# A change to a kernel

A Trainium2 kernel in raw Bass. Each change is traced through the code before it is run; then its result is given, and at the end why.

## The inputs

From the reference program:

~~~python
kernel_name = 'mk_seq_preln_d1_jaxref_r4_6215c9'
~~~

The reference program's inputs, by name, type and shape:

~~~text
L0_attn_x: float32 [8, 1024, 256]
L0_attn_in_proj_w: float32 [1024, 256]
L0_attn_conv_w: float32 [512, 512, 4]
L0_attn_conv_b: float32 [512]
L0_attn_dt_w: float32 [512, 512]
L0_attn_dt_b: float32 [512]
L0_attn_A_log: float32 [512, 16]
L0_attn_D: float32 [512]
L0_attn_B_w: float32 [16, 512]
L0_attn_C_w: float32 [16, 512]
L0_attn_out_w: float32 [256, 512]
L0_ffn_gate_w: float32 [8, 256]
L0_ffn_w_gate: float32 [8, 256, 352]
L0_ffn_w_up: float32 [8, 256, 352]
L0_ffn_w_down: float32 [8, 352, 256]
L0_ffn_sw_gate: float32 [256, 352]
L0_ffn_sw_up: float32 [256, 352]
L0_ffn_sw_down: float32 [352, 256]
L0_ffn_shared_gate_w: float32 [1, 256]
~~~

## The kernel

This version passes the check below. Parts that the changes do not touch are left out, as marked.

~~~python
from contextlib import ExitStack
import concourse.bass as bass
from concourse import mybir
F32 = mybir.dt.float32
F32R = mybir.dt.float32r
I32 = mybir.dt.int32
U32 = mybir.dt.uint32
ALU = mybir.AluOpType
ACT = mybir.ActivationFunctionType
AX = mybir.AxisListType
BATCH, SEQ, DM = 8, 1024, 256
DI, NS, TAPS = 512, 16, 4
EXPERTS, HID = 8, 352
TOK = BATCH * SEQ
P = 128
TC = 256
CHUNKS = TOK // TC
PER_SEQ = SEQ // TC
NT = TC // P
KM = DM // P
KD = DI // P
FFNS = EXPERTS + 1
# ... lines 23 to 26 left out
TILE = TC
CAP = TOK + TILE
TILES = TOK * PICKS // TILE + EXPERTS
XG_ROWS = EXPERTS * CAP + TILE
OUT_ROWS = TOK + TILE
HALO = TAPS - 1
NEAR = 4
PIECES = NS // NEAR
THRING = 2 * HB
VRING = 8
RING = 4
V_BANKS = 3
MUL_LEAD, DECAY_LEAD = 5, 3
PASSES = [(0, 0), (0, 1), (1, 0)]
BY_POOL = [0, 2, 4, 6, 8, 10, 12]
# ... lines 42 to 45 left out
EVACS, PROJ_USES, POST_USES = 4, 8, 6
HEAD = 1
class Chunk:
    def __init__(self, quad, pos):
        self.quad, self.pos = quad, pos
        self.par = pos % 2
        self.pair = quad * 2 + pos // 2
        self.index = quad * 4 + pos
    def plus(self, n):
        k = self.pos + n
        return Chunk(self.quad + k // 4, k % 4)
    def fixed(self):
        return isinstance(self.index, int)
def wait(eng, sem, value):
    if not isinstance(value, int) or value > 0:
        eng.wait_ge(sem, value)
# ... lines 62 to 64 left out
def pool_products(n):
    return sum(1 for m in BY_POOL if m < n)
# ... lines 67 to 70 left out
def build(nc, x, wx, wconv, wz, wdt, wbc, wout, conv_b, dt_b, d_skip, a_log, wgate, wgu, wd, out):
# ... lines 72 to 74 left out
    b_scratch = nc.dram_tensor("b_scratch", [2, 2 * NS, TC], F32, kind="Internal").ap()
    ctx = ExitStack()
    with ctx:
        def sb(name, shape, dt=F32):
            return ctx.enter_context(nc.sbuf_tensor(name, shape, dt))
        def sem(name):
            return ctx.enter_context(nc.semaphore(name))
# ... lines 82 to 85 left out
        w_dt = sb("w_dt", [P, KD, DI])
        w_bc = sb("w_bc", [P, KD, 2 * NS])
        w_out = sb("w_out", [P, KD, DM])
        w_rt = sb("w_rt", [P, KM, FFNS])
        ident = sb("ident", [P, P])
        diag_d = sb("diag_d", [P, KD, P])
        vec = sb("vec", [P, 3, KD])
        a_raw = sb("a_raw", [P, KD, NS])
        a_exp = sb("a_exp", [P, KD, NS])
        neg_a = sb("neg_a", [P, KD, NS])
# ... lines 96 to 104 left out
        iota_i = sb("iota_i", [P, EXPERTS], I32)
# ... lines 106 to 110 left out
        iota_f = sb("iota_f", [P, EXPERTS])
        halo_zero = sb("halo_zero", [P, KM, HALO])
# ... lines 113 to 118 left out
        xnT = [sb(f"xnT{i}", [P, KM, HALO + TC], F32R) for i in range(2)]
        uT = [sb(f"uT{i}", [P, KD, TC]) for i in range(2)]
        b_row = sb("b_row", [2 * NS, TC])
        dtu = sb("dtu", [P, KD, TC])
        zs = [sb(f"zs{i}", [P, NT, DI]) for i in range(2)]
        y_tok = sb("y_tok", [P, NT, DI])
        b_all = [sb(f"b_all{i}", [P, NEAR, TC]) for i in range(2)]
        c_all = [sb(f"c_all{i}", [P, NEAR, TC]) for i in range(PIECES)]
        room = sb("room", [P, VRING + RING + 2, KD, TC])
        v = [room[:, i, :, :] for i in range(VRING)]
        da = [room[:, VRING + i, :, :] for i in range(RING)]
        dt = [room[:, VRING + RING + i, :, :] for i in range(2)]
        carry = sb("carry", [P, NS, KD])
        yT = sb("yT", [P, KD, TC])
# ... lines 133 to 135 left out
        o_var = sb("o_var", [P, NT])
        o_rstd = sb("o_rstd", [P, NT])
# ... lines 138 to 144 stand in the diff
        r_den = sb("r_den", [P, 2, NT])
        w_sh = [sb(f"w_sh{i}", [P, NT]) for i in range(2)]
        hot = sb("hot", [P, PICKS, NT, EXPERTS])
        picked = sb("picked", [P, PICKS, NT, EXPERTS])
# ... lines 149 to 152 left out
        base = sb("base", [P, EXPERTS])
        first_row = sb("first_row", [P, EXPERTS])
        n_tok = sb("n_tok", [P, EXPERTS])
        n_tiles = sb("n_tiles", [P, EXPERTS])
        n_incl = sb("n_incl", [P, EXPERTS])
# ... lines 158 to 161 left out
        tab_zero = sb("tab_zero", [P, EXPERTS], I32)
        parts = [("t_gu", KM, 2 * HID), ("t_dn", HB, DM), ("xt", NT, ROW), ("xtT", KM, TILE), ("yt", NT, DM)]
        assert max(2 * sum(k * n for _, k, n in parts), KD * (TAPS * DI + DM) + KM * DI) <= (VRING + RING + 2) * KD * TC
# ... lines 165 to 181 left out
        hid = sb("hid", [P, THRING, TC])
        banks = [ctx.enter_context(nc.psum_tensor(f"bank{i}", [P, 512], F32)) for i in range(8)]
        tr_bank, pr_bank, o_bank, v_bank = banks[0:2], banks[2:4], banks[4], banks[5:8]
        def gu_bank(c, u, tiled):
            return v_bank[(c.par + u) % 2] if tiled else pr_bank[1] if u == 1 else o_bank
        def dn_bank(tiled):
            return v_bank[2] if tiled else pr_bank[0]
# ... lines 189 to 203 left out
        b_written = sem("b_written")
        b_loaded = [sem(f"b_loaded{i}") for i in range(2)]
# ... lines 206 to 212 stand in the diff
        xn_ready = sem("xn_ready")
        pr_ready = sem("pr_ready")
        halo_done = sem("halo_done")
        xn_low = sem("xn_low")
        evac = sem("evac")
        b_ready = sem("b_ready")
        zt_ready = sem("zt_ready")
        zs_done = sem("zs_done")
        sig_ready = sem("sig_ready")
# ... lines 222 to 227 left out
        half_ready = sem("half_ready")
# ... lines 229 to 240 left out
        lg_done = sem("lg_done")
# ... lines 242 to 245 left out
        r_exp_ready = sem("r_exp_ready")
# ... lines 247 to 267 left out
        sp_settled = sem("sp_settled")
        RSTD_STEPS = 4
# ... lines 270 to 277 stand in the diff
            return c.index * len(BY_POOL) + pool_products(n), (c.index * dve_products(NS) + dve_products(n)) * 2
        def kept(c, n):
# ... lines 280 to 290 stand in the diff
            body.start()
            c0 = Chunk(0, 0)
            body(c0, None, c0.plus(1), c0.plus(2))
            for n in range(1, 4):
                c = c0.plus(n)
                body(c, c.plus(-1), c.plus(1), c.plus(2))
            for n in range(4, CHUNKS - 4):
                c = c0.plus(n)
                body(c, c.plus(-1), c.plus(1), c.plus(2))
            for n in range(CHUNKS - 4, CHUNKS + 1):
                c = c0.plus(n)
                body(c if n < CHUNKS else None, c.plus(-1), c.plus(1) if n + 1 < CHUNKS else None,
                     c.plus(2) if n + 2 < CHUNKS else None)
            body.before_tiles()
            for pos in range(4):
                body.tile(Chunk(0, pos), False)
            for t in range(4, TILES):
                body.tile(c0.plus(t), t == TILES - 1)
        def counted(t):
            return Chunk(t.quad + CHUNKS // 4, t.pos)
        def late_of(post):
            return None if not post or (post.fixed() and post.index == 0) else post.plus(-1)
        LAST = Chunk(0, 0).plus(CHUNKS - 1)
# ... lines 314 to 318 left out
        def _(sp):
            def sp_wait(sem_, value):
                wait(sp, sem_, value)
                sp.sem_inc(sp_settled, 1)
            def load_x(c):
                sp_wait(pr_ready, c.plus(-2).index * PROJ_USES + 1)
# ... lines 325 to 328 left out
            def write_b(c):
                sp_wait(b_ready, c.index + 1)
                sp_wait(b_loaded[0], c.plus(-1).index * 32)
                sp_wait(b_loaded[1], c.plus(-1).index * 32)
                for p in range(PIECES):
                    sp_wait(c_loaded[p], c.plus(-1).index * 16)
                sp.dma_start(b_scratch[c.par, :, :], b_row[:, :]).then_inc(b_written, 16)
            def load_b(c, p):
                sp_wait(b_written, c.index * 16 + 16)
                sp_wait(v_mul, c.index * NS + NEAR * (p - 1))
# ... lines 339 to 342 left out
            def load_c(c, p):
                sp_wait(b_written, c.index * 16 + 16)
                by_pool, by_dve = products(c.plus(-1), NEAR * (p + 1))
                if BY_POOL:
                    sp_wait(pool_product, by_pool)
                sp_wait(dve_product, by_dve)
# ... lines 349 to 354 left out
            class Body(Phases):
                eng = sp
                def start(self):
# ... lines 358 to 374 left out
                    sp.dma_start(w_gu[:, :, :], wgu[EXPERTS, :, :, :]).then_inc(w_early, 16)
                    sp.dma_start(w_dn[:, :, :], wd[EXPERTS, :, :, :]).then_inc(w_early, 16)
# ... lines 377 to 398 left out
                def before_tiles(self):
                    store(LAST)
                    sp.wait_ge(tab_ready, 1)
                    for e in range(EXPERTS):
                        row = sp.value_load(tab_zero[0:1, e:e + 1], min_val=0, max_val=XG_ROWS - TILE)
                        sp.dma_start(xg_rows(row), zeros[:, :, :]).then_inc(zero_done, 16)
                    sp.wait_ge(zero_done, 16 * EXPERTS)
# ... lines 406 to 408 left out
                def load_tokens(self, t):
                    row = sp.value_load(tab[0:1, 1, bass.ds(t.index, 1)], min_val=0, max_val=XG_ROWS - TILE)
                    sp_wait(o_ready, POST_USES * CHUNKS + t.index - 1)
                    sp_wait(ids_ready, t.index - 1)
                    sp.dma_start(xt[t.par], xg_rows(row)).then_inc(xt_loaded[t.par], 16)
                def tile(self, t, last):
                    e = sp.value_load(tab[0:1, 0, bass.ds(t.index, 1)], min_val=0, max_val=EXPERTS)
# ... lines 416 to 418 left out
                    if not last:
                        self.load_tokens(t.plus(1))
# ... lines 421 to 423 left out
            def xg_rows(row):
                return xg[bass.ds(row, TILE), :].rearrange("(k p) d -> p k d", p=P)
# ... lines 426 to 429 left out
        def _(pe):
            mm = nc.tensor.matmul
            def transposes(bank, tiles):
                for n, tile in enumerate(tiles):
                    last = nc.tensor.transpose(bank[:, n * P:(n + 1) * P], tile, ident[:, :])
                return last
            def proj_norm(c):
                pe.wait_ge(xn_ready, c.index * NT + NT)
                wait(pe, zs_done, c.index * NT - 1)
                transposes(pr_bank[0], [x_in[c.par][:, k, b * P:(b + 1) * P] for b in range(KM) for k in range(NT)]) \
                    .then_inc(pr_ready, 1)
            def proj_conv(c, half, j):
                pe.wait_ge(evac, c.index * EVACS + 1)
                wait(pe, zs_done, c.index * NT)
                if half == 0 and j == 0:
                    wait(pe, h_ready, units_out(c.plus(-3), 1))
                if half == 1 and j == 0:
                    wait(pe, mix_done, c.index - 2 + HEAD)
                col = (2 * half + j) * P
                for x_part, w_part in PASSES:
                    if x_part:
                        pe.wait_ge(xn_low, c.index + 1)
                    for n, (t, b) in enumerate((t, b) for t in range(TAPS) for b in range(KM)):
                        last = mm(pr_bank[1 - half][:, j * TC:(j + 1) * TC], w_conv[w_part][:, t, b, col:col + P],
                                  xnT[x_part][:, b, t:t + TC], start=(n == 0 and (x_part, w_part) == PASSES[0]),
# ... lines 455 to 457 left out
            def proj_dt(c, half):
                pe.wait_ge(evac, c.index * EVACS + 3 + half)
                for j in range(2):
                    col = (2 * half + j) * P
                    for b in range(KD):
                        last = mm(pr_bank[half][:, j * TC:(j + 1) * TC], w_dt[:, b, col:col + P],
                                  uT[c.par][:, b, :], start=(b == 0), stop=(b == KD - 1))
                last.then_inc(pr_ready, 1)
            def proj_bc(c):
                pe.wait_ge(evac, c.index * EVACS + 3)
                for b in range(KD):
                    last = mm(pr_bank[1][0:2 * NS, 0:TC], w_bc[:, b, :], uT[c.par][:, b, :], start=(b == 0),
# ... lines 470 to 480 left out
            def skip(c):
                wait(pe, y_ready, c.index * NT)
# ... lines 483 to 486 left out
            def state_transpose(c, n):
                by_pool, by_dve = products(c, n + 1)
                if n in BY_POOL:
                    pe.wait_ge(pool_product, by_pool)
                else:
                    pe.wait_ge(dve_product, by_dve)
# ... lines 493 to 497 left out
            def post_y(c, h):
                pe.wait_ge(y_ready, c.index * NT + NT)
                wait(pe, o_free, c.index * POST_USES + h + HEAD)
                if h == 0:
                    pe.wait_ge(h_ready, units_out(c.plus(-1), 2))
# ... lines 503 to 535 left out
            def gate_up(c, u, w, xT, tiled):
# ... lines 537 to 541 left out
                elif u == 1:
                    pe.wait_ge(zs_done, (min(c.index + 3, CHUNKS) if c.fixed() else c.index + 3) * NT)
# ... lines 544 to 552 left out
            def shared_down(c):
                if c.fixed() and c.index + 4 > CHUNKS:
                    pe.wait_ge(zs_done, CHUNKS * NT)
                else:
                    pe.wait_ge(xn_low, c.index + 4)
# ... lines 558 to 568 left out
            def tile_transpose(t):
                pe.wait_ge(xt_loaded[t.par], t.pair * 16 + 16)
                pe.wait_ge(o_free, CHUNKS * POST_USES + t.index + HEAD)
                transposes(o_bank, [xt[t.par][:, k, b * P:(b + 1) * P] for b in range(KM) for k in range(NT)]) \
# ... lines 573 to 583 left out
            class Body(Phases):
                eng = pe
                def start(self):
                    pe.sem_inc(dn_ready, 1 + HEAD)
                    pe.wait_ge(x_part_loaded, 16)
                    for t in range(TAPS):
                        pe.wait_ge(tap_loaded[t], 16)
                        for b in range(KM):
                            n = t * KM + b
                            if n == TAPS * KM - 1:
# ... lines 594 to 596 left out
                                proj_norm(Chunk(0, 0))
                            for m in range(KD):
                                last = mm(banks[n][:, :], raw_x[:, m, b * P:(b + 1) * P],
                                          raw_conv[:, m, t, :], start=(m == 0), stop=(m == KD - 1))
                            last.then_inc(comp_mm, 1)
                    pe.wait_ge(comp_done, TAPS * KM)
                    pe.wait_ge(low_done, TAPS * KM)
                    pe.wait_ge(dve_const, 1)
                    pe.wait_ge(w_early, 16 * EARLY_LOADS)
                    for slot in range(NS):
                        project(Chunk(0, 0), slot)
                    proj_norm(Chunk(0, 1))
                def __call__(self, scan, post, proj, norm):
                    for slot in range(NS):
                        if slot == 0 and post:
                            state_transpose(post, NS - 2)
                            state_transpose(post, NS - 1)
# ... lines 614 to 629 left out
                            post_rank(post)
                        if proj:
                            project(proj, slot)
                        if norm and slot == 13:
                            proj_norm(norm)
                        if post:
                            for u in units_of(slot, GU_SLOT):
                                gate_up(post, u, w_gu, xn2T, False)
                def before_tiles(self):
                    shared_down(LAST)
                    tile_transpose(Chunk(0, 0))
                def tile(self, t, last):
# ... lines 642 to 645 left out
                    if not last:
                        tile_transpose(t.plus(1))
                    gate_up(c, 1, t_gu[t.par], xtT[t.par], True)
                    if not (t.fixed() and t.index == 0):
                        self.tile_down(t.plus(-1))
# ... lines 651 to 658 left out
        def _(act):
            af = nc.scalar.activation
            def decays(c, n):
                if n == 0:
                    act.wait_ge(dt_ready, c.index * NT + NT)
                wait(act, half_ready, halves(c, n - RING + 1))
# ... lines 665 to 681 stand in the diff
                af(carry[:, n, :], v[n % VRING][:, :, TC - 1], ACT.Copy).then_inc(carry_done, 1)
            def normed(dst, src, scale, shift, ready):
                for k in range(NT):
                    af(dst[:, k, 0:DM], src[:, k, :], ACT.Identity, scale=scale[:, k:k + 1],
# ... lines 686 to 689 left out
            def take_normed(c):
                act.wait_ge(pr_ready, c.index * PROJ_USES + 1)
                wait(act, xn_low, c.index)
                for part in xnT:
                    tail = part[:, :, TC:TC + HALO] if c.pos else halo_zero[:, :, :]
                    af(part[:, :, 0:HALO], tail, ACT.Copy).then_inc(halo_done, 1)
                act.wait_ge(halo_done, c.index * 2 + 2)
                af(xnT[0][:, :, HALO:HALO + TC], pr_bank[0][:, :].rearrange("p (b t) -> p b t", b=KM), ACT.Copy) \
                    .then_inc(evac, 1)
            def project(c, slot):
                done = c.index * PROJ_USES
                if slot in (2, 5):
                    h = slot // 3
                    act.wait_ge(pr_ready, done + 2 + h)
                    for j in range(2):
                        b = 2 * h + j
                        last = af(uT[c.par][:, b, :], pr_bank[1 - h][:, j * TC:(j + 1) * TC], ACT.Identity,
                                  bias=vec[:, 0, b:b + 1])
                    last.then_inc(evac, 1)
                if slot in (7, 8):
                    h = slot - 7
                    act.wait_ge(pr_ready, done + 5 + h)
                    for j in range(2):
                        b = 2 * h + j
                        block_ = pr_bank[h][:, j * TC:(j + 1) * TC]
                        last = af(block_, block_, ACT.Tanh, scale=0.5, bias=half_b[:, b:b + 1])
                    last.then_inc(sig_ready, 1)
                if slot == 6:
                    act.wait_ge(pr_ready, done + 4)
                    wait(act, b_written, c.index * 16)
                    af(b_row[:, :], pr_bank[1][0:2 * NS, 0:TC], ACT.Copy).then_inc(evac, 1)
                    act.wait_ge(evac, (c.index + 1) * EVACS)
                    act.sem_inc(b_ready, 1)
                if slot in (10, 11):
                    k = slot - 10
                    act.wait_ge(pr_ready, done + 7 + k)
                    wait(act, y_ready, c.index * NT - NT)
                    af(zs[c.par][:, k, :], pr_bank[k][:, :], ACT.Tanh, scale=0.5).then_inc(zt_ready, 1)
            def finish(c, slot):
                if slot in (1, 2):
                    h = slot - 1
                    act.wait_ge(o_ready, c.index * POST_USES + h + 1)
                    af(yT[:, 2 * h:2 * h + 2, :], o_bank[:, :].rearrange("p (b t) -> p b t", b=2), ACT.Copy) \
# ... lines 733 to 737 left out
                if slot == 7:
                    act.wait_ge(o_ready, c.index * POST_USES + 4)
                    af(xn2T[:, :, :], o_bank[:, :].rearrange("p (b t) -> p b t", b=KM), ACT.Copy).then_inc(o_free, 1)
                if slot == 10:
                    act.wait_ge(top_ready, c.index + 1)
# ... lines 743 to 749 stand in the diff
                if slot == 11:
                    wait(act, token_done, c.index)
                    af(xn2[c.par][:, :, ID_COL].bitcast(U32), token_f[:, :], ACT.Copy).then_inc(id_ready, 1)
                    act.wait_ge(id_ready, c.index + 1)
                    af(token_f[:, :], token_f[:, :], ACT.Identity, bias=chunk_col[:, 0:1]).then_inc(token_done, 1)
                if slot == 12:
                    act.wait_ge(dest_f_ready, c.index + 1)
                    af(dest[c.par][:, :], dest_f[:, :], ACT.Copy).then_inc(dest_ready, 1)
            def gate(c, u, tiled):
# ... lines 759 to 762 left out
                af(hid[0:rows, hid_slot(c, u), :], bank[0:rows, 0:TC], ACT.Tanh, scale=0.5).then_inc(th_ready, 1)
            class Body(Phases):
                eng = act
                def start(self):
                    act.wait_ge(w_small, 16 * SMALL_LOADS)
                    af(a_exp[:, :, :], a_raw[:, :, :], ACT.Exp).then_inc(a_exp_done, 1)
                    for n in range(TAPS * KM):
                        if n == TAPS:
                            norm_apply(Chunk(0, 0))
                        if n < TAPS * KM - 1:
                            act.wait_ge(comp_mm, n + 1)
                        if n == TAPS * KM - 1:
                            act.wait_ge(pool_const, 11)
                            take_normed(Chunk(0, 0))
                            act.wait_ge(comp_mm, n + 1)
                        af(w_conv[0][:, n // KM, n % KM, :], banks[n][:, :], ACT.Copy).then_inc(comp_done, 1)
                    act.wait_ge(w_early, 16 * EARLY_LOADS)
                    af(w_z[0][:, :, :], raw_z, ACT.Copy).then_inc(comp_done, 1)
                    act.wait_ge(dve_const, 3)
                    norm_apply(Chunk(0, 1))
                    for slot in range(NS):
                        project(Chunk(0, 0), slot)
                        if slot == 8:
                            decays(Chunk(0, 0), 0)
                    add_eps(Chunk(0, 0), 0, 0)
                    add_eps(Chunk(0, 0), 0, 1)
                    decays(Chunk(0, 0), 1)
                    add_eps(Chunk(0, 0), 1, 0)
                    decays(Chunk(0, 0), 2)
                    take_normed(Chunk(0, 1))
                def __call__(self, scan, post, proj, norm):
                    def ahead(n):
                        return (None, 0) if not scan else (scan, n) if n < NS else (proj, n - NS)
                    for slot in range(NS):
                        c, n = ahead(slot + DECAY_LEAD)
# ... lines 798 to 806 left out
                        if norm and slot == 4:
                            norm_apply(norm)
                        if post:
                            for u in units_of(slot, GATE_SLOT):
                                gate(post, u, False)
                        if norm and slot == 14:
                            take_normed(norm)
                        if scan and slot in BY_POOL and scan.pos != 3:
                            keep_last(scan, slot)
                        c, n = ahead(slot + 2)
                        if c:
                            add_eps(c, n, 0)
                def before_tiles(self):
                    self.turned(Chunk(0, 0))
                def turned(self, t):
                    act.wait_ge(o_ready, CHUNKS * POST_USES + t.index + 1)
                    af(xtT[t.par], o_bank[:, :].rearrange("p (b t) -> p b t", b=KM), ACT.Copy).then_inc(o_free, 1)
                def tile(self, t, last):
                    c = counted(t)
                    gate(c, 0, True)
                    if not last:
                        self.turned(t.plus(1))
                    gate(c, 1, True)
                    if not (t.fixed() and t.index == 0):
                        self.tile_out(t.plus(-1))
# ... lines 832 to 834 left out
                def tile_out(self, t):
                    act.wait_ge(dn_ready, counted(t).index + 2 + HEAD)
                    if not (t.fixed() and t.pair == 0):
                        act.wait_ge(sent[t.par], t.pair * NT * 16)
                    act.wait_ge(ids_ready, t.index + 1)
                    for k in range(NT):
                        last = af(yt[t.par][:, k, :], dn_bank(True)[:, k * DM:(k + 1) * DM], ACT.Copy,
                                  scale=wts[t.pos][:, k:k + 1])
# ... lines 843 to 847 left out
        def _(pool):
            def dt_times_u(c):
# ... lines 850 to 853 left out
                wait(pool, v_mul, c.index * NS)
# ... lines 855 to 857 left out
            def c_times_state(c, n):
                pool.wait_ge(half_ready, halves(c, n + 1))
                if c.pos != 3:
                    pool.wait_ge(carry_done, kept(c, n + 1)[0])
                pool.wait_ge(c_loaded[n // NEAR], c.index * 16 + 16)
                row = c_all[n // NEAR][:, n % NEAR:n % NEAR + 1, :].to_broadcast([P, KD, TC])
                s = v[n % VRING][:, :, :]
                nc.gpsimd.tensor_tensor(out=s, in0=s, in1=row, op=ALU.mult).then_inc(pool_product, 1)
            def b_times_dtu(c, n):
# ... lines 867 to 871 left out
                wait(pool, tr_ready, c.index * NS + n - VRING + 1)
                row = b_all[piece % 2][:, n % NEAR:n % NEAR + 1, :].to_broadcast([P, KD, TC])
# ... lines 874 to 888 left out
            def second_weight(c):
                pool.wait_ge(scat_done[c.par], c.pair * PICKS * NT * 16 + 16 + NT * 16)
                w = xn2[c.par][:, :, W_COL]
                nc.gpsimd.tensor_tensor(out=w, in0=w, in1=r_exp[:, 0, :], op=ALU.mult).then_inc(second_done, 1)
# ... lines 893 to 904 left out
            class Body(Phases):
                eng = pool
                def start(self):
                    nc.gpsimd.memset(ident[:, :], 0.0).then_inc(pool_const, 1)
# ... lines 909 to 973 left out
                def send(self, t):
# ... lines 975 to 980 left out
                    for k in range(NT):
                        nc.gpsimd.indirect_dma_start(
                            out=out[:, :], out_offset=bass.IndirectOffsetOnAxis(
                                ap=ids[t.pos][:, k:k + 1], axis=0),
# ... lines 985 to 987 left out
        def _(dve):
# ... lines 989 to 999 left out
            def stats(c, src, st, mv, step, ready, done):
                wait(dve, done, c.index * RSTD_STEPS)
# ... lines 1002 to 1007 left out
                vec_e.bn_aggr(mv[:, NT - 1, :], st[:, NT - 1, :]).then_inc(ready, 1)
            def norm_stats(c):
                dve.wait_ge(x_loaded[c.par], c.pair * 16 + 16)
                wait(dve, xn_ready, c.index * NT)
                stats(c, x_in[c.par], p_st, p_mv, Steps(norm_step, NORM_STEPS, c), p_var_ready, p_rstd_ready)
            def low_normed(c):
                dve.wait_ge(evac, c.index * EVACS + 1)
                vec_e.tensor_tensor(out=xnT[1][:, :, HALO:HALO + TC],
                                    in0=pr_bank[0][:, :].rearrange("p (b t) -> p b t", b=KM),
                                    in1=xnT[0][:, :, HALO:HALO + TC], op=ALU.subtract).then_inc(xn_low, 1)
            def proj_dt(c, h):
                dve.wait_ge(sig_ready, c.index * 2 + h + 1)
                vec_e.tensor_scalar(out=dt[c.par][:, 2 * h:2 * h + 2, :],
                                    in0=pr_bank[h][:, :].rearrange("p (j t) -> p j t", j=2),
                                    scalar1=1.0, scalar2=2.0 * DT_MIN, op0=ALU.add, op1=ALU.max) \
                    .then_inc(dt_ready, 1)
            def proj_gate(c, k):
                dve.wait_ge(zt_ready, c.index * NT + k + 1)
                g = zs[c.par][:, k, :]
                vec_e.scalar_tensor_tensor(out=g, in0=g, scalar=1.0, in1=pr_bank[k][:, :], op0=ALU.add,
                                           op1=ALU.mult).then_inc(zs_done, 1)
            def scans(c, n, flag):
                if n % 2 == 0:
                    with dve.If(flag > 0):
                        dve.wait_ge(da_ready, c.index * NS + n + 2)
                        pair = room[:, VRING + n % RING:VRING + n % RING + 2, :, :]
                        vec_e.tensor_scalar_max(pair, pair, CLIP_EXP).then_inc(clip_done, 1)
                        dve.wait_ge(clip_done, c.index * (NS // 2) + n // 2 + 1)
                        settle()
                dve.wait_ge(da_ready, c.index * NS + n + 1)
                by_pool, by_dve = kept(c.plus(-1), n + 1)
# ... lines 1039 to 1051 stand in the diff
            def c_times_state(c, n):
                dve.wait_ge(c_loaded[n // NEAR], c.index * 16 + 16)
                row = c_all[n // NEAR][:, n % NEAR:n % NEAR + 1, :].to_broadcast([P, 2, TC])
# ... lines 1055 to 1065 stand in the diff
                for k in range(NT):
                    vec_e.scalar_tensor_tensor(out=y_tok[:, k, :], in0=tr_bank[k][:, :], scalar=0.5,
                                               in1=zs[c.par][:, k, :], op0=ALU.mult, op1=ALU.mult) \
                        .then_inc(y_ready, 1)
            def finish(c, slot, step):
                if slot == 0:
                    post_gate(c)
                if slot == 4:
# ... lines 1074 to 1076 left out
                    step.did(vec_e.tensor_tensor(out=r, in0=o_bank[:, :], in1=r, op=ALU.add))
                    step.sync()
                    dve.sem_inc(o_free, 1)
# ... lines 1080 to 1092 stand in the diff
                        step.did(vec_e.max_index(top_i[:, k, :], top[:, k, :], lg[:, k, 0:EXPERTS]))
                    step.sync()
                    full = [P, PICKS, NT, EXPERTS]
                    vec_e.tensor_tensor(
                        out=hot[:, :, :, :],
                        in0=o_bank[:, NT * FFNS:NT * FFNS + EXPERTS].unsqueeze(1).unsqueeze(1).to_broadcast(full),
# ... lines 1099 to 1102 left out
                if slot == 11:
# ... lines 1104 to 1107 left out
                    for n in range(PICKS):
                        last = vec_e.tensor_tensor(
                            out=picked[:, n, :, :],
                            in0=o_bank[:, 0:NT * EXPERTS].rearrange("p (k e) -> p k e", k=NT), in1=hot[:, n, :, :],
                            op=ALU.mult)
                    step.did(last)
                    vec_e.tensor_copy(base[:, :], o_bank[:, NT * EXPERTS:(NT + 1) * EXPERTS]).then_inc(o_free, 1)
# ... lines 1115 to 1135 left out
            def tile_table():
# ... lines 1137 to 1161 left out
                did(vec_e.tensor_scalar_min(t_row[:, :], t_row[:, :], float(EXPERTS * CAP)))
                vec_e.tensor_copy(tab[:, 1, :], t_row[:, :]).then_inc(tab_ready, 1)
            class Body(Phases):
                eng = dve
                def start(self):
# ... lines 1167 to 1171 left out
                    for b in range(KD):
                        last = vec_e.tensor_scalar(out=diag_d[:, b, :], in0=ident[:, :], scalar1=vec[:, 2, b:b + 1],
# ... lines 1174 to 1184 left out
                    vec_e.reduce_max(a_max[:, 0:1], a_exp[:, :, :].rearrange("p b n -> p (b n)"), AX.X) \
                        .then_inc(dve_const, 1)
                    norm_stats(Chunk(0, 0))
                    for n in range(TAPS * KM):
                        if n == TAPS * KM - 1:
                            low_normed(Chunk(0, 0))
                            dve.wait_ge(w_early, 16 * EARLY_LOADS)
                            vec_e.tensor_scalar_mul(w_bc[:, :, 0:NS], w_bc[:, :, 0:NS], 0.5)
                        dve.wait_ge(comp_done, n + 1)
                        vec_e.tensor_tensor(out=w_conv[1][:, n // KM, n % KM, :], in0=banks[n][:, :],
                                            in1=w_conv[0][:, n // KM, n % KM, :], op=ALU.subtract) \
                            .then_inc(low_done, 1)
                    dve.wait_ge(comp_done, TAPS * KM + 1)
                    vec_e.tensor_tensor(out=w_z[1][:, :, :], in0=raw_z, in1=w_z[0][:, :, :], op=ALU.subtract) \
                        .then_inc(low_done, 1)
                    norm_stats(Chunk(0, 1))
# ... lines 1201 to 1205 left out
                    dve.wait_ge(evac, 3)
                    for h in range(2):
                        proj_dt(Chunk(0, 0), h)
                        dve.wait_ge(dt_ready, h + 1)
                        last = vec_e.tensor_tensor(out=dtu[:, 2 * h:2 * h + 2, :], in0=dt[0][:, 2 * h:2 * h + 2, :],
                                                   in1=uT[0][:, 2 * h:2 * h + 2, :], op=ALU.mult)
                    last.then_inc(dtu_ready, 1)
                    proj_gate(Chunk(0, 0), 0)
                    proj_gate(Chunk(0, 0), 1)
                    low_normed(Chunk(0, 1))
                def __call__(self, scan, post, proj, norm):
                    step = Steps(post_step, POST_STEPS, post) if post else None
                    for slot in range(NS):
                        if scan:
                            scans(scan, slot, self.flag)
                        if scan and slot not in BY_POOL:
# ... lines 1222 to 1224 left out
                        if proj and slot in (8, 9):
                            proj_dt(proj, slot - 8)
                        if proj and slot == 11:
                            proj_gate(proj, 0)
                            proj_gate(proj, 1)
                        if norm and slot == 15:
                            low_normed(norm)
                        if norm and slot == 2:
                            norm_stats(norm)
                        if post:
                            for u in units_of(slot, GATE_SLOT):
                                gated(post, u, False)
# ... lines 1237 to 1241 left out
                def tile(self, t, last):
# ... lines 1243 to 1245 left out
                    if not (t.fixed() and t.quad == 0):
                        dve.wait_ge(sent[t.par], (t.pair - 1) * NT * 16)
                    vec_e.tensor_copy(ids[t.pos][:, :], xt[t.par][:, :, ID_COL].bitcast(U32))
                    vec_e.tensor_copy(wts[t.pos][:, :], xt[t.par][:, :, W_COL]).then_inc(ids_ready, 1)
# ... lines 1250 to 1291 left out
~~~

## The check

Each version is built for the chip and then run in the instruction-level simulator with its race detector on. The run must end, and the outputs must be finite and agree with the reference within bounds. A version can fail by a data race, a semaphore race, a deadlock, NaN or inf, wrong values, a read of memory that it has not written, or a refusal by the build. The simulator fills memory that was never written with NaN and refuses most reads of bytes that still belong to an earlier tile.

## Change 1, to the kernel above

~~~diff
--- before.py
+++ after.py
@@ -138,7 +138,7 @@
         o_shift = sb("o_shift", [P, NT])
         xn2 = [sb(f"xn2_{i}", [P, NT, ROW]) for i in range(2)]
         xn2T = sb("xn2T", [P, KM, TC])
-        lg = sb("lg", [P, NT, FFNS])
+        lg_shared = sb("lg_shared", [P, NT])
         top = sb("top", [P, NT, 8])
         top_i = sb("top_i", [P, NT, 8], U32)
         r_exp = sb("r_exp", [P, 2, NT])
@@ -206,7 +206,7 @@
         c_loaded = [sem(f"c_loaded{i}") for i in range(PIECES)]
         pool_product = sem("pool_product")
         dve_product = sem("dve_product")
-        dve_kept = sem("dve_kept")
+        half_kept = sem("half_kept")
         norm_step = sem("norm_step")
         p_var_ready = sem("p_var_ready")
         p_rstd_ready = sem("p_rstd_ready")
@@ -270,8 +270,8 @@
         NORM_STEPS = NT + NT - 1
         POST_STEPS = 1 + NT + (NT - 1) + (NT - 1) + NT + 2
         EARLY_LOADS, SMALL_LOADS = 7, 4
-        def v_slot(n, h):
-            return v_bank[(2 * n + h) % V_BANKS]
+        def v_slot(c, n, h):
+            return v_bank[(halves(c, n) + h) % V_BANKS]
         def halves(c, n):
             return (c.index * NS + n) * 2
         def products(c, n):
@@ -280,11 +280,8 @@
             before_c = c.quad * 3 + min(c.pos, 3)
             return before_c * len(BY_POOL) + pool_products(n), (before_c * dve_products(NS) + dve_products(n)) * 2
         def before(c, n, h):
-            k = 2 * n + h
-            if k >= V_BANKS:
-                return c, (k - V_BANKS) // 2, (k - V_BANKS) % 2
-            last = [m for m in range(2 * NS) if m % V_BANKS == k][-1]
-            return c.plus(-1), last // 2, last % 2
+            k = halves(c, n) + h - V_BANKS
+            return None if k < 0 else (Chunk(0, 0).plus(k // (2 * NS)), k // 2 % NS, k % 2)
         def hid_slot(c, u):
             return (u + c.par * UNITS) % THRING
         def run(body):
@@ -665,17 +662,23 @@
                 for b in range(KD):
                     last = af(da[n % RING][:, b, :], dt[c.par][:, b, :], ACT.Exp, scale=neg_a[:, b, n:n + 1])
                 last.then_inc(da_ready, 1)
+            def keep_half(c, n, h):
+                last = v_slot(c, n, h)[:, :].rearrange("p (j t) -> p j t", j=2)[:, :, TC - 1]
+                af(carry[:, n, 2 * h:2 * h + 2], last, ACT.Copy).then_inc(half_kept, 1)
+                act.wait_ge(half_kept, kept(c, n)[1] + h + 1)
+            def bank_free(c, n, h):
+                if n in BY_POOL:
+                    act.wait_ge(half_ready, halves(c, n) + h + 1)
+                else:
+                    act.wait_ge(dve_product, products(c, n)[1] + h + 1)
+                    if c.pos != 3:
+                        keep_half(c, n, h)
             def add_eps(c, n, h):
                 act.wait_ge(v_mul, c.index * NS + n + 1)
-                c_, n_, h_ = before(c, n, h)
-                if n_ in BY_POOL:
-                    wait(act, half_ready, halves(c_, n_) + h_ + 1)
-                elif not (c.fixed() and c.index == 0 and c_ is not c):
-                    if c_.pos != 3:
-                        act.wait_ge(dve_kept, kept(c_, n_)[1] + h_ + 1)
-                    else:
-                        act.wait_ge(dve_product, products(c_, n_)[1] + h_ + 1)
-                af(v_slot(n, h)[:, :], v[n % VRING][:, 2 * h:2 * h + 2, :].rearrange("p b t -> p (b t)"), ACT.Identity,
+                last = before(c, n, h)
+                if last:
+                    bank_free(*last)
+                af(v_slot(c, n, h)[:, :], v[n % VRING][:, 2 * h:2 * h + 2, :].rearrange("p b t -> p (b t)"), ACT.Identity,
                    bias=eps_col[:, 0:1]).then_inc(v_ready, 1)
             def keep_last(c, n):
                 act.wait_ge(half_ready, halves(c, n + 1))
@@ -743,7 +746,8 @@
                     wait(act, second_done, c.index)
                     for k in range(NT):
                         af(r_exp[:, 0, k:k + 1], top[:, k, 0:1], ACT.Exp, scale=-1.0, bias=top[:, k, 1:2])
-                    af(r_exp[:, 1, :], lg[:, :, EXPERTS], ACT.Exp, scale=-1.0).then_inc(r_exp_ready, 1)
+                    act.wait_ge(lg_done, c.index + 1)
+                    af(r_exp[:, 1, :], lg_shared[:, :], ACT.Exp, scale=-1.0).then_inc(r_exp_ready, 1)
                     act.wait_ge(r_exp_ready, c.index + 1)
                     af(r_den[:, :, :], r_exp[:, :, :], ACT.Identity, scale=2.0, bias=two_col[:, 0:1]) \
                         .then_inc(r_den_ready, 1)
@@ -1039,13 +1043,13 @@
                 if c.pos and n in BY_POOL:
                     dve.wait_ge(carry_done, by_pool)
                 if c.pos and n not in BY_POOL:
-                    dve.wait_ge(dve_kept, by_dve)
+                    dve.wait_ge(half_kept, by_dve)
                 for h in range(2):
                     dve.wait_ge(v_ready, halves(c, n) + h + 1)
                     for j in range(2):
                         b = 2 * h + j
                         init = carry[:, n, b:b + 1] if c.pos else 0.0
-                        p = v_slot(n, h)[:, j * TC:(j + 1) * TC]
+                        p = v_slot(c, n, h)[:, j * TC:(j + 1) * TC]
                         s = v[n % VRING][:, b, :] if n in BY_POOL else p
                         last = vec_e.tensor_tensor_scan(s, da[n % RING][:, b, :], p, init, ALU.mult, ALU.add)
                     last.then_inc(half_ready, 1)
@@ -1055,11 +1059,8 @@
                 for h in range(2):
                     dve.wait_ge(half_ready, halves(c, n) + h + 1)
                     vec_e.tensor_tensor(out=v[n % VRING][:, 2 * h:2 * h + 2, :],
-                                        in0=v_slot(n, h)[:, :].rearrange("p (j t) -> p j t", j=2), in1=row,
+                                        in0=v_slot(c, n, h)[:, :].rearrange("p (j t) -> p j t", j=2), in1=row,
                                         op=ALU.mult).then_inc(dve_product, 1)
-                    last = v_slot(n, h)[:, :].rearrange("p (j t) -> p j t", j=2)[:, :, TC - 1]
-                    if c.pos != 3:
-                        vec_e.tensor_copy(carry[:, n, 2 * h:2 * h + 2], last).then_inc(dve_kept, 1)
             def post_gate(c):
                 dve.wait_ge(tr_ready, (c.index + 1) * NS)
                 dve.wait_ge(zs_done, (c.index + 1) * NT)
@@ -1080,13 +1081,13 @@
                     stats(c, x1[c.par], o_st, o_mv, step, o_var_ready, o_rstd_ready)
                 if slot == 9:
                     dve.wait_ge(o_ready, c.index * POST_USES + 5)
-                    vec_e.tensor_copy(lg[:, :, :], o_bank[:, 0:NT * FFNS].rearrange("p (k e) -> p k e", k=NT)) \
-                        .then_inc(lg_done, 1)
-                    dve.wait_ge(lg_done, c.index + 1)
                     settle()
+                    lg = o_bank[:, 0:NT * FFNS].rearrange("p (k e) -> p k e", k=NT)
                     for k in range(NT - 1):
                         step.did(vec_e.max(top[:, k, :], lg[:, k, 0:EXPERTS]))
                     vec_e.max(top[:, NT - 1, :], lg[:, NT - 1, 0:EXPERTS]).then_inc(top_ready, 1)
+                    wait(dve, r_exp_ready, c.index)
+                    vec_e.tensor_copy(lg_shared[:, :], lg[:, :, EXPERTS]).then_inc(lg_done, 1)
                     dve.wait_ge(top_ready, c.index + 1)
                     settle()
                     for k in range(NT):
~~~

### Trace

1. The diff, hunk by hunk.
- `lg` [P, 2, 9] in SBUF is replaced by `lg_shared` [P, 2].
- Semaphore `dve_kept` becomes `half_kept`.
- `v_slot` takes `c`; the bank is the global half number `halves(c, n) + h` modulo 3, over banks 5 to 7.
- `before` returns the half three global positions back, or None.
- ScalarE gains `keep_half` (copy of the last column from `v_slot` in PSUM into `carry`, increments `half_kept`) and `bank_free`; `add_eps` calls them.
- ScalarE slot 10 waits on `lg_done` and reads `lg_shared`.
- `scans` waits on `half_kept` and uses the new `v_slot`.
- VectorE `c_times_state` loses its `carry` copy.
- VectorE slot 9 reads the logits straight from `o_bank` for `max` and `max_index`, and copies one column into `lg_shared`.

2. Bank numbering. Global half g = 32·index + 2n + h, bank g mod 3. `before` gives k = g − 3, the same bank. For chunk 0, (0,0), (0,1), (1,0) have g = 0, 1, 2 and return None; these are the three calls in `start`. For chunk 1, (0,0): g = 32, k = 29, which is chunk 0, n = 29 // 2 % 16 = 14, h = 1; 32 mod 3 = 29 mod 3 = 2. For (1,0): g = 34, k = 31, chunk 0, n = 15, h = 1. Writer and readers all use the same function, so they name the same bank.

3. `half_kept` count. Every half g gets one `bank_free` from `add_eps` of g + 3, in rising g provided the omitted call of `add_eps(.., 1)` alternates with the printed one. `dve_products(NS)` = 16 − 7 = 9, so 18 increments per chunk with pos ≠ 3. Chunk 0, n = 1, h = 0: `kept(c, 1)[1]` = 0, so ScalarE waits for 1 after its first copy. Chunk 4 (quad 1, pos 0): `before_c` = 3, start 54 = 3·18. The last three halves of chunk 31 get no `bank_free`, but chunk 31 has pos 3 and keeps nothing. The self-wait is met by its own increment each time.

4. Does ScalarE's copy collide with VectorE in the bank? `bank_free` waits `dve_product ≥ products(c, n)[1] + h + 1`, the product that reads that bank last; the product itself waited on `half_ready`. ScalarE then waits `half_kept` before `add_eps` overwrites the bank, and VectorE's next access waits on `v_ready`. A ScalarE read of PSUM in fp32 is legal. Closed by `act.wait_ge(dve_product, ...)`.

5. `carry` ordering. The write of `carry[:, n, 2h:2h+2]` for chunk c follows the product of half h, which follows the scans that read those two columns as `init`. The read in chunk c+1 waits `half_kept ≥ kept(c, n+1)[1]`; for n = 1 in chunk 1 that is 2, both halves. The latest copy, chunk c (15,1), is made in `add_eps(c+1, 1, 0)`, long before the scan of state 15 in c+1. ScalarE's new waits are on `dve_product` values that precede the old `dve_kept` ones or on older `half_ready` values, and VectorE waits on copies about a chunk old. No cycle appears here.

6. The v banks in the tile phase. After chunk 31 no ScalarE copy from them remains outstanding. The first tile waits are left out.

7. `lg_shared`. The writer is the new `tensor_copy` with `lg_done`; ScalarE waits `lg_done ≥ c.index + 1` before its read. The overwrite for the next chunk waits `r_exp_ready ≥ c.index`, the increment on that very read for chunk c − 1; for chunk 0 `wait` skips the value 0. Both directions hold. ScalarE's slot 10 of chunk c − 1 lies a whole body earlier, so no hang results.

8. Is ScalarE in `o_bank` during slot 9? Its last access is the slot 7 copy into `xn2T` with `o_free`. The logits (`o_ready` value 6c + 5) are computed from `xn2T`, and VectorE waits for that value. ScalarE's slot 10 reads only SBUF. The `gate` reads of `o_bank` for units with u ≠ 1 sit behind TensorE writes whose waits are left out.

9. How long is `o_bank` now read? Before: one copy, then `dve.wait_ge(lg_done, ...)`, then the `hot` instruction. Now two `max`, one copy and two `max_index` read it. The order in slot 9 is: `max` k = 0 (step), `max` k = 1 (`top_ready`), copy (`lg_done`), wait `top_ready`, `max_index` twice, `step.sync()`, then the `hot` instruction, which itself reads `o_bank[:, 18:26]`. The line carrying that instruction's increment is left out. With six uses per chunk, `o_free` increments visible are: two `yT` copies, slot 4, slot 7 and slot 11, which leaves one for use 5, and it must lie on or after the `hot` read, since that read is of the same bank. So TensorE's next write (`post_rank`, use 6) follows `hot`, and `hot` follows `step.sync()`, which covers the first `max` and both `max_index`; the second `max` is covered by the `top_ready` wait.

10. The copy into `lg_shared` is the remaining reader. The removed line `dve.wait_ge(lg_done, c.index + 1)` was VectorE's own wait on its copy out of `o_bank`. The new copy reads `o_bank` columns 8 and 17 and is in neither `step` nor `top_ready`. Is TensorE's overwrite of columns 0 to 23 ordered behind it? No VectorE wait names `lg_done`. The link is the later increment by an instruction of the same queue. The Trainium skill, page "PSUM — Partial Sum Buffer", states that the VectorE queue is strict FIFO and that an engine-attached increment fires on completion; the warnings on VectorE concern a read after a write by the instruction just before, and this is a read followed by another engine's write. Two `max_index` instructions issued after the copy must complete before `hot` starts. The printed code already rests on this at slot 11: the `picked` reads of `o_bank` carry a step, and `o_free` rides on the later `base` copy with no wait between them. A later VectorE completion therefore stands for the earlier reads, and the suspicion shrinks to a residual risk.

11. Operand legality. `max` has one tensor input, now in PSUM. `max_index` has `top` in SBUF and `lg` in PSUM, one PSUM input. The same PSUM page exempts the match-load and find-index pair from the one-input limit, so PSUM inputs there are foreseen. Outputs stay in SBUF. The `lg` local is defined in the slot 9 block that also holds `max_index`. `POST_STEPS` is unchanged, and the number of `step.did` calls is too. No printed line still uses `dve_kept` or the old `lg`; omitted lines are not visible. SBUF use shrinks.

12. Weighing. Counts, banks and `carry` hand-over close in steps 2 to 5. The riskiest new access is the `lg_shared` copy out of `o_bank` against TensorE's next write, closed only through `step.sync()` and the later increment on VectorE's FIFO queue; a data race there is the first alternative, a build refusal of PSUM inputs for `max_index` the second. The forecast is a pass.

Verdict before the run: it passes the check (chance of passing: 70 in 100).

### Result

The version passed the check.

## Why change 1 passed

A near version deadlocked:

~~~text
DeadlockException: Deadlock detected!
simulate(): machine quiescent with 30 timeline(s) still parked — deadlock:
  core 0 I-185: parked on SemWait { wait: SyncWait { sync_type: semaphore, id: 144, ant_name: Some("v_mul"), wait_mode: sem_ge_imm, wait_value: Some(24), wait_reg: None }, receive_overhead_ns: 0 }
  core 0 I-20313: parked on SemWait { wait: SyncWait { sync_type: semaphore, id: 126, ant_name: Some("half_kept"), wait_mode: sem_ge_imm, wait_value: Some(17), wait_reg: None }, receive_overhead_ns: 8 }
[cut]
~~~

From that version to this one (the hunks that bear on the fault; 16 others are left out):

~~~diff
--- before.py
+++ after.py
@@ -274,6 +271,6 @@
         POST_STEPS = 1 + NT + (NT - 1) + (NT - 1) + NT + 2
         EARLY_LOADS, SMALL_LOADS = 7, 4
-        def v_slot(n, h):
-            return v_bank[(2 * n + h) % V_BANKS]
+        def v_slot(c, n, h):
+            return v_bank[(halves(c, n) + h) % V_BANKS]
         def halves(c, n):
             return (c.index * NS + n) * 2
@@ -284,9 +281,6 @@
             return before_c * len(BY_POOL) + pool_products(n), (before_c * dve_products(NS) + dve_products(n)) * 2
         def before(c, n, h):
-            k = 2 * n + h
-            if k >= V_BANKS:
-                return c, (k - V_BANKS) // 2, (k - V_BANKS) % 2
-            last = [m for m in range(2 * NS) if m % V_BANKS == k][-1]
-            return c.plus(-1), last // 2, last % 2
+            k = halves(c, n) + h - V_BANKS
+            return None if k < 0 else (Chunk(0, 0).plus(k // (2 * NS)), k // 2 % NS, k % 2)
         def hid_slot(c, u):
             return (u + c.par * UNITS) % THRING
@@ -680,19 +663,22 @@
                     last = af(da[n % RING][:, b, :], dt[c.par][:, b, :], ACT.Exp, scale=neg_a[:, b, n:n + 1])
                 last.then_inc(da_ready, 1)
+            def keep_half(c, n, h):
+                last = v_slot(c, n, h)[:, :].rearrange("p (j t) -> p j t", j=2)[:, :, TC - 1]
+                af(carry[:, n, 2 * h:2 * h + 2], last, ACT.Copy).then_inc(half_kept, 1)
+                act.wait_ge(half_kept, kept(c, n)[1] + h + 1)
+            def bank_free(c, n, h):
+                if n in BY_POOL:
+                    act.wait_ge(half_ready, halves(c, n) + h + 1)
+                else:
+                    act.wait_ge(dve_product, products(c, n)[1] + h + 1)
+                    if c.pos != 3:
+                        keep_half(c, n, h)
             def add_eps(c, n, h):
                 act.wait_ge(v_mul, c.index * NS + n + 1)
-                c_, n_, h_ = before(c, n, h)
-                if n_ in BY_POOL:
-                    wait(act, half_ready, halves(c_, n_) + h_ + 1)
-                elif not (c.fixed() and c.index == 0 and c_ is not c):
-                    act.wait_ge(dve_product, products(c_, n_)[1] + h_ + 1)
-                    if c_.pos != 3:
-                        keep_half(c_, n_, h_)
-                af(v_slot(n, h)[:, :], v[n % VRING][:, 2 * h:2 * h + 2, :].rearrange("p b t -> p (b t)"), ACT.Identity,
+                last = before(c, n, h)
+                if last:
+                    bank_free(*last)
+                af(v_slot(c, n, h)[:, :], v[n % VRING][:, 2 * h:2 * h + 2, :].rearrange("p b t -> p (b t)"), ACT.Identity,
                    bias=eps_col[:, 0:1]).then_inc(v_ready, 1)
-            def keep_half(c, n, h):
-                last = v_slot(n, h)[:, :].rearrange("p (j t) -> p j t", j=2)[:, :, TC - 1]
-                af(carry[:, n, 2 * h:2 * h + 2], last, ACT.Copy).then_inc(half_kept, 1)
-                act.wait_ge(half_kept, kept(c, n)[1] + h + 1)
             def keep_last(c, n):
                 act.wait_ge(half_ready, halves(c, n + 1))
~~~

`keep_half` makes ScalarE wait on its own count, `kept(c, n)[1] + h + 1`. That value assumes the copies come in rising (n, h) order. This rule comes from the code. The line that keeps the order is `k = halves(c, n) + h - V_BANKS`, together with the global numbering in `v_slot`. Across the first chunk boundary the freed halves are 29, 30, 31, which are (14,1), (15,0), (15,1), with waits 16, 17, 18.

The near version kept the per-chunk `before`. Since 32 is no multiple of 3, `last` is 30, 31, 29 for k = 0, 1, 2. States 1, 3, ..., 13 give 14 copies and (14,0) is the 15th. `add_eps` of chunk 1, (0,0), then copies (15,0) as the 16th and waits for 16 + 0 + 1 = 17, which only ScalarE's own later copies can supply. This matches `half_kept` with `wait_value: Some(17)`; `I-20313` is likely that wait. The `v_mul` wait for 24 is likely `load_b` for chunk 1, piece 3 (16 + 8), stalled downstream.

The same `before` stood in the original kernel. There VectorE raised `dve_kept` in state order and ScalarE only waited on it. The unreachable wait would hang a chip too (not run).

The trace in hindsight. The forecast was right. Steps 2 and 3 decided it: k = 29 and 31 at the boundary, and copies "in rising g". Step 12 ranked the `lg_shared` copy above this ordering, where the near version failed.

Step 9 is false in "`o_free` increments visible are: two `yT` copies": their increments are left out, and three are printed in `finish` (slots 4, 7, 11). Placing use 5's release on `hot` was an inference. Step 3 rested on the omitted `dve_products` and `add_eps(.., 1)` call, steps 6 and 8 on omitted waits, steps 9 and 10 on the omitted `Steps`.

The pass shows the build accepts PSUM inputs for `max_index` and no race was reported on `o_bank`. The chip is not run.

To carry over. When a counted increment moves to another engine and is issued from a slot-reuse lookup, list the order of those calls across the chunk boundary and compare it with the wait formula, above all where the ring size (3) does not divide the uses per chunk (32).
